# A change to a kernel

A Trainium2 kernel in Tile. Each change is traced through the code before it is run; then its result is given, and at the end why.

## The inputs

The reference program's inputs, by name, type and shape:

~~~text
L0_attn_x: float32 [2, 2048, 256]
L0_attn_Wi: float32 [1024, 256]
L0_attn_bi: float32 [1024]
L0_attn_conv_w: float32 [512, 1, 4]
L0_attn_conv_b: float32 [512]
L0_attn_Wdt: float32 [512, 32]
L0_attn_bdt: float32 [512]
L0_attn_A_log: float32 [512, 16]
L0_attn_Bm: float32 [512, 16]
L0_attn_Cm: float32 [512, 16]
L0_attn_Dv: float32 [512]
L0_attn_Wo: float32 [256, 512]
L0_attn_bo: float32 [256]
L0_ffn_W1: float32 [8, 1024, 256]
L0_ffn_b1: float32 [8, 1024]
L0_ffn_W2: float32 [8, 256, 1024]
L0_ffn_b2: float32 [8, 256]
~~~

## The kernel

This version passes the check below.

~~~python
from contextlib import ExitStack
import concourse.bass as bass
import concourse.tile as tile
from concourse import mybir
from concourse.masks import make_identity
from concourse._compat import with_exitstack
F32 = mybir.dt.float32
AF = mybir.ActivationFunctionType
ALU = mybir.AluOpType
AX = mybir.AxisListType
P = 128
DM = 256
DI = 512
NS = 16
NK = 4
RK = 32
G = 8
INTER = 1024
TB = 1024
NB = 4
NJ = TB // P
GT = 4
NQ = DI // P
NJ2 = 2
NPAIR = 8
HC = 64
NM = 4
NH = DM // P
NO = INTER // P
CH = 512
EPS = 1e-5
LA = 3
LN_EXP = "natural_log_exp_and_others"
ORDER = [(0, 0), (0, 1), (1, 0), (1, 1), (0, 2), (0, 3), (1, 2), (1, 3)]
NPOS = len(ORDER)
PER = NPAIR * NPOS
C_BI, C_CW, C_CB, C_BDT, C_AL, C_BM, C_CM, C_DV = 0, 8, 24, 28, 32, 96, 160, 224
C_END = 228
@with_exitstack
def macaron_kernel(ctx: ExitStack, tc: tile.TileContext, x, wi_t, wo_t, wdt_t, par, w1, w2_t, b1, b2, bo, out):
    nc = tc.nc
    V, S, T, GP = nc.vector, nc.scalar, nc.tensor, nc.gpsimd
    const = ctx.enter_context(tc.tile_pool(name="const", bufs=1))
    wpool = ctx.enter_context(tc.tile_pool(name="wpool", bufs=2))
    p1 = ctx.enter_context(tc.tile_pool(name="p1", bufs=1))
    p2 = ctx.enter_context(tc.tile_pool(name="p2", bufs=2))
    p3 = ctx.enter_context(tc.tile_pool(name="p3", bufs=3))
    p4 = ctx.enter_context(tc.tile_pool(name="p4", bufs=4))
    p5 = ctx.enter_context(tc.tile_pool(name="p5", bufs=5))
    p8 = ctx.enter_context(tc.tile_pool(name="p8", bufs=8))
    ps_y = ctx.enter_context(tc.tile_pool(name="ps_y", bufs=1, space=bass.MemoryType.PSUM))
    ps_v = ctx.enter_context(tc.tile_pool(name="ps_v", bufs=2, space=bass.MemoryType.PSUM))
    ps = ctx.enter_context(tc.tile_pool(name="ps", bufs=3, space=bass.MemoryType.PSUM))
    ctx.enter_context(tc.manual_schedule())
    def softplus(o, i, bias):
        return S.activation(o, i, AF.Softplus, bias=bias)
    def bank(name):
        return ps.tile([P, CH], F32, tag="ps", name=name)
    S.preload_act_table_set(LN_EXP)
    x_t, w_sb = {}, {}
    def load_x(s, h):
        x_t[s, h] = p4.tile([P, GT, DM], F32, tag="x", name=f"x_{s}_{h}")
        r0 = s * TB + h * CH
        nc.sync.dma_start(x_t[s, h], x[r0 : r0 + CH, :].rearrange("(j p) d -> p j d", p=P))
    def load_w(g, k):
        w1v = w1[g].rearrange("(p oc) h -> p oc h", p=P)
        w2v = w2_t[g].rearrange("(p oc) h -> p oc h", p=P)
        a = wpool.tile([P, NO // 2, DM], F32, tag="w1", name=f"w1_{g}_{k}")
        b = wpool.tile([P, NO // 2, DM], F32, tag="w2", name=f"w2_{g}_{k}")
        nc.sync.dma_start(a, w1v[:, k * NO // 2 : (k + 1) * NO // 2, :])
        nc.sync.dma_start(b, w2v[:, k * NO // 2 : (k + 1) * NO // 2, :])
        w_sb[g, k] = (a, b)
    load_x(0, 0)
    for k in range(2):
        load_w(0, k)
    load_x(0, 1)
    par_p = const.tile([P, NJ2, C_AL], F32, name="par_p")
    par_all = p1.tile([P, 4, 3 * NQ * NS], F32, tag="xi", name="par_all")
    for n in range(4):
        S.dma_start(par_all[n * 32 : (n + 1) * 32], par[:, C_AL:C_DV].rearrange("(b c) a -> c b a", b=4))
    dv_sb = const.tile([P, NQ], F32, name="dv_sb")
    S.dma_start(dv_sb, par[:, C_DV:C_END])
    for i in range(NJ2):
        for h in range(2):
            S.dma_start(par_p[h * HC : (h + 1) * HC, i, :], par[i * HC : (i + 1) * HC, :C_AL])
    par_g = const.tile([P, 3, NQ, 4, NM], F32, name="par_g")
    for n in range(4):
        r = slice(n * 32, (n + 1) * 32)
        for b in range(4):
            V.tensor_copy(
                par_g[r, :, :, b, :],
                par_all[r, b, :].rearrange("p (t q n m) -> p t q n m", t=3, q=NQ, n=4)[:, :, :, n, :],
            )
    a_log, b_g, c_g = (par_g[:, t].rearrange("p q b m -> p (q b m)") for t in range(3))
    def pair_par(c, width, j, k=0):
        c += (j // NJ2) * width + k
        return par_p[:, j % NJ2, c : c + 1]
    b1_sb = const.tile([P, G * NO], F32, name="b1_sb")
    S.dma_start(b1_sb, b1.rearrange("p g o -> p (g o)"))
    wi_sb = const.tile([P, NH, 2 * DI], F32, name="wi_sb")
    S.dma_start(wi_sb, wi_t.rearrange("(hh p) d -> p hh d", p=P))
    wdt_sb = const.tile([P, DI], F32, name="wdt_sb")
    wo_sb = const.tile([P, NPAIR, DM], F32, name="wo_sb")
    for h in range(2):
        S.dma_start(wdt_sb[h * HC : h * HC + RK, :], wdt_t)
    def load_wo():
        for h in range(2):
            nc.sync.dma_start(wo_sb[h * HC : (h + 1) * HC, :, :], wo_t.rearrange("(j c) m -> c j m", c=HC))
    ident = const.tile([P, P], F32, name="ident")
    make_identity(nc, ident)
    mean_w = const.tile([P, P], F32, name="mean_w")
    GP.memset(mean_w, 1.0 / DI)
    sel_half = const.tile([P, P], F32, name="sel_half")
    GP.memset(sel_half, 0.0)
    for r in (0, 32, 64, 96):
        GP.memset(sel_half[r : r + 1, :], 0.5)
    nc.sync.dma_start(sel_half[1:2, :], sel_half[0:1, :])
    b1_pad = const.tile([P, 2, NO, 32], F32, name="b1_pad")
    GP.memset(b1_pad, 0.0)
    bo_all = const.tile([P, 1, DM], F32, name="bo_all")
    S.dma_start(bo_all[:, 0, :], bo.to_broadcast((P, DM)))
    halo = const.tile([HC, NQ, NJ2, NK - 1], F32, name="halo")
    state = const.tile([P, NPAIR * 2 * NM], F32, name="state")
    neg_a = const.tile([P, NPAIR * 2 * NM], F32, name="neg_a")
    S.activation(neg_a, a_log, AF.Exp)
    V.tensor_scalar_mul(neg_a, neg_a, -1.0)
    sel_rep = const.tile([P, P], F32, name="sel_rep")
    sel32 = sel_rep[:, 0:32]
    GP.tensor_tensor(sel32, ident[:, 0:32], ident[:, 32:64], ALU.add)
    for b in range(2, 4):
        GP.tensor_tensor(sel32, sel32, ident[:, b * 32 : (b + 1) * 32], ALU.add)
    for b in range(1, 4):
        GP.tensor_copy(sel_rep[:, b * 32 : (b + 1) * 32], sel32)
    wy = const.tile([P, NPAIR * 2 * NM, 32], F32, name="wy")
    for i in range(NPAIR * 2 * NM):
        GP.tensor_scalar(
            wy[:, i, :], sel32, c_g[:, i : i + 1], b_g[:, i : i + 1],
            ALU.mult, ALU.mult,
        )
    dv_mean = const.tile([P, 1], F32, name="dv_mean")
    pt = bank("pt_dv")
    T.matmul(pt[:, :NQ], lhsT=mean_w, rhs=dv_sb, start=True, stop=True)
    V.tensor_reduce(dv_mean, pt[:, :NQ], AX.X, ALU.add)
    wc, bc, held_row, held_wc = {}, {}, {}, {}
    def combine(g, k, hh):
        if (k, hh) == (0, 0):
            held_wc[g] = bank(f"pwc_{g}")
        pt = held_wc[g]
        a, b = w_sb[g, k]
        for oc in range(NO // 2):
            T.matmul(
                pt[:, hh * DM : (hh + 1) * DM], lhsT=a[:, oc, hh * P : (hh + 1) * P], rhs=b[:, oc, :],
                start=(k == 0 and oc == 0), stop=(k == 1 and oc == NO // 2 - 1),
            )
    def combined(g):
        wc[g] = p4.tile([P, NH, DM], F32, tag="wc", name=f"wc_{g}")
        S.activation(wc[g].rearrange("p a b -> p (a b)"), held_wc.pop(g), AF.Copy, scale=0.5)
    def pad_bias(g):
        GP.tensor_copy(b1_pad[:, g % 2, :, 0], b1_sb[:, g * NO : (g + 1) * NO])
    def bias_pe(g):
        pt = bank(f"pbc_{g}")
        for oc in range(NO):
            k = oc % 4
            T.matmul(
                pt[k * 32 : (k + 1) * 32, :DM], lhsT=b1_pad[:, g % 2, oc, :], rhs=w_sb[g, oc // 4][1][:, k, :],
                start=(oc < 4), stop=(oc >= 4), tile_position=(0, k * 32),
            )
        held_row[g] = pt
    def bias_act(g):
        row = p1.tile([P, DM], F32, tag="brow", name=f"brow_{g}")
        S.copy(row, held_row[g][:, :DM])
        nc.sync.dma_start(row[1:2, :], b2[g : g + 1, :])
        held_row[g] = row
    def spread_pe(g):
        pt = bank(f"pbs_{g}")
        T.matmul(pt[:, :DM], lhsT=sel_half, rhs=held_row[g], start=True, stop=True)
        held_row[g] = pt
    def spread_act(g):
        bc[g] = p4.tile([P, 1, DM], F32, tag="bc", name=f"bc_{g}")
        S.copy(bc[g][:, 0, :], held_row.pop(g)[:, :DM])
    class Norm:
        def __init__(self, xs, dst, name):
            self.xs, self.dst, self.name, self.xn, self.pt = xs, dst, name, {}, {}
        def tile(self, tag, shape):
            return p2.tile([P, *shape], F32, tag=tag, name=f"{tag}_{self.name}")
        def stats(self):
            st, self.mv = self.tile("st", [GT, 6]), self.tile("mv", [GT, 2])
            for j in range(GT):
                V.bn_stats(st[:, j, :], self.xs[:, j, :])
            for j in range(GT):
                V.bn_aggr(self.mv[:, j, :], st[:, j, :])
            self.ve = self.tile("ve", [GT])
            V.tensor_scalar_add(self.ve, self.mv[:, :, 1], EPS)
        def rough(self):
            self.ex = self.tile("ex", [GT])
            S.activation(self.ex, self.ve, AF.Ln)
            S.activation(self.ex, self.ex, AF.Exp, scale=-0.5)
        def newton(self):
            ex, ve = self.ex, self.ve
            V.tensor_tensor(ve, ve, ex, ALU.mult)
            V.scalar_tensor_tensor(ve, ve, -0.5, ex, ALU.mult, ALU.mult)
            self.rs, self.nm = self.tile("rs", [GT]), self.tile("nm", [GT])
            V.scalar_tensor_tensor(self.rs, ve, 1.5, ex, ALU.add, ALU.mult)
            V.scalar_tensor_tensor(self.nm, self.mv[:, :, 0], -1.0, self.rs, ALU.mult, ALU.mult)
        def normalise(self, pair, eng):
            self.xn[pair] = p2.tile([P, 2, DM], F32, tag="xn", name=f"xn_{self.name}_{pair}")
            for k in range(2):
                j = 2 * pair + k
                o, i, sc, sh = self.xn[pair][:, k, :], self.xs[:, j, :], self.rs[:, j : j + 1], self.nm[:, j : j + 1]
                if eng is S:
                    S.activation(o, i, AF.Identity, bias=sh, scale=sc)
                else:
                    eng.tensor_scalar(o, i, sc, sh, ALU.mult, ALU.add)
        def turn_pe(self, pair):
            pt = self.pt[pair] = bank(f"ptr_{self.name}_{pair}")
            for hh in range(NH):
                for k in range(2):
                    c = hh * DM + k * P
                    T.transpose(pt[:, c : c + P], self.xn[pair][:, k, hh * P : (hh + 1) * P], ident)
        def turn_act(self, pair):
            S.copy(self.dst(pair), self.pt.pop(pair).rearrange("p (a b) -> p a b", a=NH))
    class Ffn(Norm):
        def __init__(self, s, h, name):
            self.g, self.xt = 2 * s + h, {}
            super().__init__(x_t[s, h], self.place, f"{name}_{s}_{h}")
        def place(self, pair):
            self.xt[pair] = p2.tile([P, NH, 2 * P], F32, tag="xnt", name=f"xnt_{self.name}_{pair}")
            return self.xt[pair]
        def bias(self, eng):
            eng.tensor_tensor(self.xs, self.xs, bc[self.g].to_broadcast((P, GT, DM)), ALU.add)
        def product(self, pair):
            pt = self.pt[pair] = bank(f"pf_{self.name}_{pair}")
            for k in range(2):
                for hh in range(NH):
                    T.matmul(pt[:, k * DM : (k + 1) * DM], lhsT=self.xt[pair][:, hh, k * P : (k + 1) * P],
                             rhs=wc[self.g][:, hh, :], start=(hh == 0), stop=(hh == NH - 1))
        def add(self, pair):
            part = self.xs[:, 2 * pair : 2 * pair + 2, :]
            V.tensor_tensor(part, self.pt.pop(pair).rearrange("p (a b) -> p a b", a=2), part, ALU.add)
    xn2t = {}
    class Second(Norm):
        def __init__(self, s, h):
            self.s, self.h = s, h
            super().__init__(x_t[s, h], self.place, f"l2_{s}_{h}")
        def place(self, pair):
            key = self.s, self.h
            if key not in xn2t:
                xn2t[key] = p3.tile([P, NH, CH], F32, tag="xn2t", name=f"xn2t_{self.s}_{self.h}")
            return xn2t[key][:, :, pair * 2 * P : (pair + 1) * 2 * P]
        def newton(self):
            super().newton()
            self.sc, self.sb = self.tile("sc", [GT]), self.tile("sb", [GT])
            V.tensor_scalar(self.sc, self.rs, dv_mean, 1.0, ALU.mult, ALU.add)
            V.tensor_scalar_mul(self.sb, self.nm, dv_mean)
        def residual(self):
            for j in range(GT):
                GP.tensor_scalar(self.xs[:, j, :], self.xs[:, j, :], self.sc[:, j : j + 1], self.sb[:, j : j + 1],
                                 ALU.mult, ALU.add)
        def residual_bias(self):
            GP.tensor_tensor(self.xs, self.xs, bo_all.to_broadcast((P, GT, DM)), ALU.add)
    dts, reps, vs, zs, v_sb = {}, {}, {}, {}, {}
    class Prepare:
        def __init__(self, s, q):
            self.s, self.q, self.n, self.pt = s, q, f"{s}_{q}", {}
        def project(self, k, name):
            pt = bank(f"{name}_{self.n}_{k}")
            for hh in range(NH):
                for h in range(2):
                    T.matmul(pt[h * HC : (h + 1) * HC, :], lhsT=wi_sb[:, hh, k : k + HC],
                             rhs=xn2t[self.s, h][:, hh, :], start=(hh == 0), stop=(hh == NH - 1))
            return pt
        def pair(self, i):
            return NJ2 * self.q + i
        def inner_pe(self, i):
            self.pt[i] = self.project(self.pair(i) * HC, "pxi")
        def inner_act(self, i):
            if i == 0:
                self.xi = p1.tile([P, NJ2, NK - 1 + CH], F32, tag="xi", name=f"xi_{self.n}")
                if self.s % 2 == 0:
                    GP.memset(self.xi[:HC, :, : NK - 1], 0.0)
                else:
                    GP.tensor_copy(self.xi[:HC, :, : NK - 1], halo[:, self.q, :, :])
            S.activation(self.xi[:, i, NK - 1 :], self.pt.pop(i), AF.Identity, bias=pair_par(C_BI, 1, self.pair(i)))
        def edges(self):
            nc.sync.dma_start(self.xi[HC:, :, : NK - 1], self.xi[:HC, :, CH:])
            if self.s % 2 == 0:
                nc.sync.dma_start(halo[:, self.q, :, :], self.xi[HC:, :, CH:])
        def centre(self):
            self.u = p1.tile([P, NJ2, CH], F32, tag="u", name=f"u_{self.n}")
            for i in range(NJ2):
                S.activation(self.u[:, i, :], self.xi[:, i, NK - 1 :], AF.Identity, bias=pair_par(C_CB, 1, self.pair(i)),
                             scale=pair_par(C_CW, NK, self.pair(i), NK - 1))
        def tap(self, k):
            for i in range(NJ2):
                tap = p1.tile([P, CH], F32, tag="tap", name=f"tap_{self.n}_{k}_{i}")
                GP.tensor_scalar(tap, self.xi[:, i, k : k + CH], pair_par(C_CW, NK, self.pair(i), k), 0.0,
                                 ALU.mult, ALU.add)
                GP.tensor_tensor(self.u[:, i, :], self.u[:, i, :], tap, ALU.add)
        def tap_dve(self, k):
            for i in range(NJ2):
                V.scalar_tensor_tensor(self.u[:, i, :], self.xi[:, i, k : k + CH], pair_par(C_CW, NK, self.pair(i), k),
                                       self.u[:, i, :], ALU.mult, ALU.add)
        def dt_pe(self, j):
            pt = self.pt["dt", j] = bank(f"pdt_{self.s}_{j}")
            for h in range(2):
                r = slice(h * HC, h * HC + RK)
                T.matmul(pt[h * HC : (h + 1) * HC, :], lhsT=wdt_sb[r, j * HC : (j + 1) * HC],
                         rhs=self.xi[r, 0, NK - 1 :], start=True, stop=True)
        def dt_act(self, j):
            dts[self.s, j] = p8.tile([P, CH], F32, tag="dt", name=f"dt_{self.s}_{j}")
            softplus(dts[self.s, j], self.pt.pop(("dt", j)), pair_par(C_BDT, 1, j))
        def exp_table(self):
            S.preload_act_table_set(LN_EXP)
        def gate_pe(self, i):
            self.pt["z", i] = self.project(DI + self.pair(i) * HC, "pz")
        def silu(self):
            S.activation(self.u, self.u, AF.Silu)
            zs[self.s, self.q] = p5.tile([P, NJ2, CH], F32, tag="z", name=f"z_{self.n}")
            for i in range(NJ2):
                S.activation(zs[self.s, self.q][:, i, :], self.pt.pop(("z", i)), AF.Silu,
                             bias=pair_par(C_BI + NQ, 1, self.pair(i)))
            self.exp_table()
        def drive(self, eng):
            v_sb[self.s, self.q] = p1.tile([P, NJ2, CH], F32, tag="v", name=f"v_{self.n}")
            for i in range(NJ2):
                eng.tensor_tensor(v_sb[self.s, self.q][:, i, :], self.u[:, i, :], dts[self.s, self.pair(i)], ALU.mult)
    def spread_dt(s, j, k):
        t = p4.tile([P, TB], F32, tag="rep", name=f"rep_{s}_{j}_{k}")
        for n in range(4):
            for h in range(2):
                r = h * HC + k * 32
                nc.sync.dma_start(t[n * 32 : (n + 1) * 32, h * CH : (h + 1) * CH], dts[s, j][r : r + 32, :])
        reps[s, j, k] = t
    def spread_v(s, j, k):
        t = ps_v.tile([P, TB], F32, tag="v", name=f"pv_{s}_{j}_{k}")
        for h in range(2):
            r = slice(h * HC + k * 32, h * HC + (k + 1) * 32)
            T.matmul(t[:, h * CH : (h + 1) * CH], lhsT=sel_rep[r, :], rhs=v_sb[s, j // NJ2][r, j % NJ2, :],
                     start=True, stop=True)
        vs[s, j, k] = t
    def place_of(t):
        s, j = divmod(t // NPOS, NPAIR)
        k, m = ORDER[t % NPOS]
        return s, j, k, m, (j * 2 + k) * NM + m
    decs, gs, pys = {}, {}, {}
    def exponential(t):
        s, j, k, m, i = place_of(t)
        decs[t] = p4.tile([P, TB], F32, tag="dec", name=f"dec_{s}_{i}")
        S.activation(decs[t], reps[s, j, k], AF.Exp, scale=neg_a[:, i : i + 1])
    def scan(t):
        s, j, k, m, i = place_of(t)
        g = gs[k, m] = p5.tile([P, TB], F32, tag="g", name=f"g_{s}_{i}")
        V.tensor_tensor_scan(
            g, decs.pop(t), vs[s, j, k], 0.0 if s % 2 == 0 else state[:, i : i + 1], ALU.mult, ALU.add
        )
        if s % 2 == 0:
            GP.tensor_copy(state[:, i : i + 1], g[:, TB - 1 : TB])
    def output(s, j, m):
        if m == 0:
            pys[s, j] = ps_y.tile([P, CH], F32, tag="py", name=f"py_{s}_{j}")
        for h in range(2):
            for k in range(2):
                r = h * HC + k * 32
                T.matmul(pys[s, j][r : r + 32, :], lhsT=wy[:, (j * 2 + k) * NM + m, :],
                         rhs=gs[k, m][:, h * CH : (h + 1) * CH], start=(m == 0), stop=(m == NM - 1))
    def gated(s, j):
        z = zs[s, j // NJ2][:, j % NJ2, :]
        V.tensor_tensor(z, pys.pop((s, j)), z, ALU.mult)
    held_po = {}
    def project_out(s, pair, k):
        if k == 0:
            held_po[s, pair] = [bank(f"po_{s}_{h}_{pair}") for h in range(2)]
        c = (2 * pair + k) * P
        for j in range(NPAIR):
            for h in range(2):
                r = slice(h * HC, (h + 1) * HC)
                T.matmul(held_po[s, pair][h][:, k * DM : (k + 1) * DM], lhsT=zs[s, j // NJ2][r, j % NJ2, c : c + P],
                         rhs=wo_sb[r, j, :], start=(j == 0), stop=(j == NPAIR - 1))
    def add_out(s, pair, h):
        part = x_t[s, h][:, 2 * pair : 2 * pair + 2, :]
        V.tensor_tensor(part, held_po[s, pair][h].rearrange("p (a b) -> p a b", a=2), part, ALU.add)
    def store(s, h):
        r0 = s * TB + h * CH
        nc.sync.dma_start(out[r0 : r0 + CH, :].rearrange("(j p) d -> p j d", p=P), x_t[s, h])
    pad_bias(0)
    pad_bias(1)
    first = [Ffn(0, h, "f1") for h in range(2)]
    for f in first:
        f.stats()
        f.rough()
        f.newton()
        if f is first[0]:
            for pair in range(2):
                f.normalise(pair, (V, S)[pair])
                f.turn_pe(pair)
                f.turn_act(pair)
            for hh in range(2):
                for k in range(2):
                    combine(0, k, hh)
            combined(0)
            bias_pe(0)
            bias_act(0)
            for k in range(2):
                load_w(1, k)
    second = [Second(0, h) for h in range(2)]
    for f, l in zip(first, second):
        if f is first[1]:
            for hh in range(2):
                for k in range(2):
                    combine(1, k, hh)
            combined(1)
            bias_pe(1)
            bias_act(1)
            for pair in range(2):
                f.normalise(pair, (V, S)[pair])
                f.turn_pe(pair)
                f.turn_act(pair)
        for pair in range(2):
            f.product(pair)
        spread_pe(f.g)
        spread_act(f.g)
        f.bias(V)
        for pair in range(2):
            f.add(pair)
        l.stats()
        l.rough()
        l.newton()
        for pair in range(2):
            l.normalise(pair, (V, S)[pair])
        for pair in range(2):
            l.turn_pe(pair)
            l.turn_act(pair)
    begin = Prepare(0, 0)
    for i in range(NJ2):
        begin.inner_pe(i)
        begin.inner_act(i)
    begin.edges()
    begin.centre()
    for j in range(NJ2):
        begin.dt_pe(j)
        begin.dt_act(j)
    for i in range(NJ2):
        begin.gate_pe(i)
    for k in (2, 1, 0):
        begin.tap_dve(k)
    begin.silu()
    for k in range(2):
        spread_dt(0, 0, k)
    begin.drive(V)
    for k in range(2):
        spread_v(0, 0, k)
    for l in second:
        l.residual()
        l.residual_bias()
    load_wo()
    for k in range(2):
        load_w(2, k)
    plan = {}
    def at(t, fn, *a):
        plan.setdefault(t, []).append(lambda: fn(*a))
    def put(t, make, *steps):
        box = []
        at(t, lambda: box.append(make()))
        for d, method, *a in steps:
            at(t + d, lambda method=method, a=a: getattr(box[0], method)(*a))
    def put_ffn(t, s, h, name):
        put(t, lambda: Ffn(s, h, name), (0, "stats"), (2, "rough"), (2, "newton"),
            (3, "normalise", 0, GP), (3, "normalise", 1, GP), (4, "bias", GP),
            (4, "turn_pe", 0), (5, "turn_act", 0), (5, "turn_pe", 1), (6, "turn_act", 1),
            (6, "product", 0), (7, "add", 0), (7, "product", 1), (8, "add", 1))
    def put_second(t, s, h):
        put(t, lambda: Second(s, h), (0, "stats"), (2, "rough"), (2, "newton"),
            (3, "normalise", 0, GP), (3, "normalise", 1, GP), (5, "residual"), (6, "residual_bias"),
            (4, "turn_pe", 0), (5, "turn_act", 0), (5, "turn_pe", 1), (6, "turn_act", 1))
    def put_prepare(t, s, q):
        steps = [(0, "inner_pe", 0), (1, "inner_act", 0), (1, "inner_pe", 1), (2, "inner_act", 1), (2, "edges"),
                 (3, "centre"), (4, "tap", 2), (5, "tap", 1), (7, "tap", 0),
                 (9, "gate_pe", 0), (9, "gate_pe", 1), (10, "silu"), (11, "drive", GP)]
        if q == 0:
            for j in range(NPAIR):
                d = 3 if j < NPAIR // 2 else 6
                steps += [(d, "dt_pe", j), (d, "dt_act", j)] + ([(d, "exp_table")] if j % 4 == 3 else [])
        put(t, lambda: Prepare(s, q), *steps)
    for j in range(NJ2, NPAIR):
        at(0 if j < 5 else 1, begin.dt_pe, j)
        at(0 if j < 5 else 1, begin.dt_act, j)
        if j in (4, 7):
            at(0 if j < 5 else 1, begin.exp_table)
    for s in range(NB):
        b = s * PER
        for j in range(NPAIR):
            t = b + j * NPOS
            nxt = (s, j + 1) if j + 1 < NPAIR else (s + 1, 0)
            if nxt[0] < NB:
                for k in range(2):
                    at(t + (3 if (s, j) == (0, 0) else 0), spread_dt, *nxt, k)
            at(t + NPOS + 1, gated, s, j)
        for q in range(NQ):
            if q + 1 < NQ:
                put_prepare(b + q * 2 * NPOS, s, q + 1)
            elif s + 1 < NB:
                put_prepare(b + q * 2 * NPOS, s + 1, 0)
        e = b + PER
        for pair in range(2):
            for k in range(2):
                at(e + 3 + 3 * pair + k, project_out, s, pair, k)
            for h in range(2):
                at(e + 5 + 3 * pair, add_out, s, pair, h)
        if s + 1 < NB:
            for h in range(2):
                put_ffn(e + 9 + 4 * h, s, h, "f3")
                at(e + 18 + 4 * h, store, s, h)
            g = 2 * s + 2
            for h in range(2):
                if s == 0:
                    at(b + 3 + h, load_x, 1, h)
                else:
                    at(b + 20 + 4 * h, load_x, s + 1, h)
                for hh in range(2):
                    for k in range(2):
                        at(b + 19 + 6 * h + 2 * hh + k, combine, g + h, k, hh)
                at(b + 18 + 6 * h, pad_bias, g + h)
                at(b + 23 + 6 * h, combined, g + h)
                at(b + 23 + 6 * h, bias_pe, g + h)
                at(b + 24 + 6 * h, bias_act, g + h)
                at(b + 26 + 6 * h, spread_pe, g + h)
                at(b + 27 + 6 * h, spread_act, g + h)
                if g + h + 1 < G:
                    for k in range(2):
                        at(b + 24 + 6 * h, load_w, g + h + 1, k)
                put_ffn(b + 25 + 6 * h, s + 1, h, "f1")
                put_second(b + 34 + 6 * h, s + 1, h)
    end = NB * PER
    for t in range(LA):
        exponential(t)
    for t in range(end):
        s, j, k, m, _ = place_of(t)
        if t + LA < end:
            exponential(t + LA)
        scan(t)
        pos = t % NPOS
        if pos in (5, 7) and t + NPOS - pos < end:
            ns, nj = divmod(t // NPOS + 1, NPAIR)
            spread_v(ns, nj, k)
        for fn in plan.pop(t, []):
            fn()
        if k == 1:
            output(s, j, m)
    for t in sorted(plan):
        for fn in plan[t]:
            fn()
    last = [Ffn(NB - 1, h, "f3") for h in range(2)]
    for f in last:
        f.stats()
        f.rough()
        f.newton()
        for pair in range(2):
            f.normalise(pair, (V, S)[pair])
        f.bias(GP)
        for pair in range(2):
            f.turn_pe(pair)
            f.turn_act(pair)
    for h, f in enumerate(last):
        for pair in range(2):
            f.product(pair)
            f.add(pair)
        store(NB - 1, h)
def kernel(**inputs):
    import numpy as np
    import concourse.bacc as bacc
    from concourse.bass_utils import run_bass_kernel_spmd
    a = {k: np.asarray(v) for k, v in inputs.items()}
    f = {k[3:]: v for k, v in a.items()}
    def channels(v):
        v = v.reshape(-1, P, *v.shape[1:])
        return np.swapaxes(v, 0, 1).reshape(P, -1)
    c = np.ascontiguousarray
    par = np.concatenate(
        [channels(f[k]) for k in (
            "attn_bi", "attn_conv_w", "attn_conv_b", "attn_bdt", "attn_A_log", "attn_Bm", "attn_Cm", "attn_Dv")],
        axis=1,
    )
    arrays = {
        "x": c(f["attn_x"].reshape(NB * TB, DM)),
        "wi_t": c(f["attn_Wi"].T),
        "wo_t": c(f["attn_Wo"].T),
        "wdt_t": c(f["attn_Wdt"].T),
        "par": c(par),
        "w1": c(f["ffn_W1"]),
        "w2_t": c(f["ffn_W2"].transpose(0, 2, 1)),
        "b1": c(f["ffn_b1"].reshape(G, P, NO).transpose(1, 0, 2)),
        "b2": c(f["ffn_b2"]),
        "bo": c(f["attn_bo"].reshape(1, DM)),
    }
    nc = bacc.Bacc("TRN2", target_bir_lowering=False, num_devices=1)
    args = [
        nc.dram_tensor(f"in_{name}", v.shape, mybir.dt.from_np(v.dtype), kind="ExternalInput").ap()
        for name, v in arrays.items()
    ]
    out = nc.dram_tensor("out_0", (NB * TB, DM), F32, kind="ExternalOutput").ap()
    with tile.TileContext(nc) as tc:
        macaron_kernel(tc, *args, out)
    r = run_bass_kernel_spmd(nc, [{f"in_{k}": v for k, v in arrays.items()}], core_ids=[0])
    return r.results[0]["out_0"].reshape(2, 2048, DM)
~~~

## The check

Each version is built for the chip and then run in the instruction-level simulator with its race detector on. The run must end, and the outputs must be finite and agree with the reference within bounds. A version can fail by a data race, a semaphore race, a deadlock, NaN or inf, wrong values, a read of memory that it has not written, or a refusal by the build. The simulator fills memory that was never written with NaN and refuses most reads of bytes that still belong to an earlier tile. Tile gives a tile its slot at its first write; tiles of one tag take their slots in the order in which the code first writes them, while other ready work may be reordered; a deadlock over slots is found when the kernel is built.

## Change 1, to the kernel above

~~~diff
--- before.py
+++ after.py
@@ -467,7 +467,7 @@
         put(t, lambda: Ffn(s, h, name), (0, "stats"), (2, "rough"), (2, "newton"),
             (3, "normalise", 0, GP), (3, "normalise", 1, GP), (4, "bias", GP),
             (4, "turn_pe", 0), (5, "turn_act", 0), (5, "turn_pe", 1), (6, "turn_act", 1),
-            (6, "product", 0), (7, "add", 0), (7, "product", 1), (8, "add", 1))
+            (7, "product", 0), (9, "add", 0), (8, "product", 1), (10, "add", 1))
     def put_second(t, s, h):
         put(t, lambda: Second(s, h), (0, "stats"), (2, "rough"), (2, "newton"),
             (3, "normalise", 0, GP), (3, "normalise", 1, GP), (5, "residual"), (6, "residual_bias"),
@@ -503,13 +503,13 @@
         e = b + PER
         for pair in range(2):
             for k in range(2):
-                at(e + 3 + 3 * pair + k, project_out, s, pair, k)
+                at(e + 3 + 4 * pair + k, project_out, s, pair, k)
             for h in range(2):
-                at(e + 5 + 3 * pair, add_out, s, pair, h)
+                at(e + 7 + 4 * pair, add_out, s, pair, h)
         if s + 1 < NB:
             for h in range(2):
-                put_ffn(e + 9 + 4 * h, s, h, "f3")
-                at(e + 18 + 4 * h, store, s, h)
+                put_ffn(e + 12 + 4 * h, s, h, "f3")
+                at(e + 23 + 4 * h, store, s, h)
             g = 2 * s + 2
             for h in range(2):
                 if s == 0:
~~~

### Trace

1. Hunks, no judgement.
   - `put_ffn`: products move from 6/7 to 7/8 and adds from 7/8 to 9/10. This serves both "f1" and "f3" and touches "ps" banks (3 slots), "xnt" and "x" tiles.
   - Output projection: pair 1 starts at e+7 instead of e+6; `add_out` moves from e+5/e+8 to e+7/e+11. It touches `held_po` banks.
   - "f3" starts at e+12+4h (was e+9+4h); `store` is at e+23+4h (was e+18+4h). It touches the "x" tag (4 slots), "wc" and "bc".

2. `add` against `store`. The last f3 add for h=0 is at e+12+10 = e+22, and the store is at e+23. For h=1 the add is at e+26 and the store at e+27. For f1, put at b+25, the last add is at b+35, while `put_second` at b+34 does its "stats" at offset 0. Is the statistic now taken before the add? V executes `bn_stats` over `self.xs` at b+34, where adds now fall at b+34 (pair 0) and b+35 (pair 1). Before the change they fell at b+32 and b+33.

3. That is a value fault. `Second.stats` at b+34 reads all four j of `x_t[s+1, 0]`, while `add` for pair 1, with columns j=2,3, comes later in code at b+35. For pair 0 at b+34, `put_ffn` is registered before `put_second`, so its add comes first. For h=1, f1 is put at b+31, with adds at b+40 and b+41, and the second norm's stats are at b+40: the same shape. Dependencies follow code order, so the statistic for tokens in j=2,3 would miss the first FFN's product. The result would be finite and wrong, if the run gets that far.

4. "ps" banks around the projection. Pair 0 holds two banks from e+3 to `add_out` at e+7. Pair 1's `project_out` at the same e+7 is registered after those adds, so two banks pass on. They stay held until e+11. `gate_pe` 0 and 1 at e+9 want two more, four against three slots. Does PE then wait on itself? The second `pz` waits for S's read of the first `pz` in `silu` at e+10 or for V's `add_out` at e+11, whichever frees a bank first. V's scans at e+10 and e+11 use decs issued by S at e+7 and e+8, before `silu` at e+10, and the `spread_v` issued at e+7. Their "g" slots come from e+5 and e+6, read by outputs at e+7 and e+6. V therefore reaches e+11 and frees the banks: a stall, no cycle.

5. "zs" (5 slots). `zs[s+1,1]` is first written at e+10 and takes the slot of `zs[s,0]`, last read by `project_out` at e+8. This is ordered correctly. "wc": `combined` at b+23+6h takes the slot last read by the f3 product at b+20+4h, so 20<23 and 24<29. "bc": the f3 bias at b+16+4h precedes b+27+6h. Both close.

6. "x" slots. `load_x` is at `b + 20 + 4 * h` for s≥1, unchanged. Take s=1, b=64: `load_x(2, 0)` is at t=84. Tiles x_0_0, x_0_1, x_1_0, x_1_1 fill the four slots, so x_2_0 needs that of x_0_0. The last accesses of x_0_0 are f3 (e=64): adds at 85 and 86, store at 87. Previously the store was at 82, before 84.

7. Can the load wait harmlessly? Both are `nc.sync.dma_start`, the load is written first, and `tc.manual_schedule()` is entered for the whole kernel, so its written order is taken as the engine's order. The load at 84 waits for the release of x_0_0, which needs the store at 87 behind it on the same queue. That closes a cycle. h=1 repeats it: load at 88, store at 91. The s=2 trip gives load 148 against store 151. The s=0 trip loads at 3 and 4 with free slots and is unaffected.

8. Ranking. The slot cycle of step 7 is met when the kernel is built, at the first steady trip, before any value exists. The early statistics of step 3 would give finite wrong values only if the schedule let the store pass the load; how `manual_schedule` treats that is not printed, which leaves wrong values as the second possibility. The forecast is a deadlock over the "x" slots.

Verdict before the run: it deadlocks (chance of passing: 2 in 100).

### Result

The version deadlocked.

~~~text
DeadlockException: Deadlock detected!
Tile x_2_0_2301 (needed by I-2302, InstDMACopy from kernel.py::64) is waiting for a slot of tag 'x' of pool 'p4' (bufs=4); all of that tag's slots are held by x_0_0_91, x_0_1_101, x_1_0_712, x_1_1_729.
Tile dec_1_30_2476 (needed by I-2477, InstActivation from kernel.py::349) is waiting for a slot of tag 'dec' of pool 'p4' (bufs=4); all of that tag's slots are held by dec_1_26_2422, dec_1_27_2455, dec_1_28_2347, dec_1_29_2381.
If the tiles on a line above must be live at the same time, raise bufs= for their tag or give some of them another tag.
  line 601, in kernel: with tile.TileContext(nc) as tc:
~~~

## Trying a fix

Step 7: `x_2_0_2301` needs the slot of `x_0_0_91`, released by the store at 87, behind the load at 84. The tag "x" has bufs=4; the "dec" line is likely a consequence. Loads must follow stores. Step 3 also stands: second-norm statistics must follow the last add.

~~~diff
--- before.py
+++ after.py
@@ -516,5 +516,5 @@
                     at(b + 3 + h, load_x, 1, h)
                 else:
-                    at(b + 20 + 4 * h, load_x, s + 1, h)
+                    at(b + 24 + 4 * h, load_x, s + 1, h)
                 for hh in range(2):
                     for k in range(2):
@@ -530,5 +530,5 @@
                         at(b + 24 + 6 * h, load_w, g + h + 1, k)
                 put_ffn(b + 25 + 6 * h, s + 1, h, "f1")
-                put_second(b + 34 + 6 * h, s + 1, h)
+                put_second(b + 35 + 6 * h, s + 1, h)
     end = NB * PER
     for t in range(LA):
~~~

Stores at b+23 and b+27 now precede loads at b+24 and b+28, ahead of stats at b+25 and b+31. Second stats at b+35 and b+41 are registered after the adds there. The last `turn_act` falls at b+47, before `inner_pe` at b+48. The risk is the three "ps" banks: at b+25 `combine` waits for the add or for `silu` at b+26, whichever frees a bank first, and the inputs of both need no later PE work. A pass is expected. Chance of passing: 88 in 100.

The patched version passed the check.

The run confirms that the two moved lines together build and give right values in the simulator; the patched version was not run on a chip. It cures the cycle and keeps every delay of the change. It gives up lead time: `load_x` comes one position before the first-norm statistics for h=0 and three for h=1, instead of five and seven. Neither moved line was tested alone: the message bears out the `load_x` line, while for the `put_second` line only the code order speaks.

## Why change 1 failed

A tile in a full tag gets its slot only after the last use of the tile that holds it. When that last use is a `store` on the queue that also carries the waiting load, and `tc.manual_schedule()` fixes that queue's order as written, the store has to be written first. Both are `nc.sync.dma_start` under `tc.manual_schedule()`. In the passing kernel the stores at 82 and 86 came before the loads at 84 and 88.

The second rule was not run as a fault: `stats` has to come in code after the last `add` on its tile, as it did with adds at b+32 and b+33 before b+34.

On a chip. The build stops while the instructions are being ordered, so no program exists and nothing reaches a chip.

The trace in hindsight. Step 6, with step 7, decided it, and both hold. Step 7 took the written order as the queue order from `tc.manual_schedule()`, whose body is not printed; the message supports that. Step 8 left open whether the store might pass the load; the result says it did not. The early statistics of step 3 were never run: the build stopped first, and the patched version puts `stats` at b+35 and b+41, after the adds registered there.

To carry over. When a scheduled change delays the last use or store of a tile in a full tag, compare its place with that of the load that takes the same slot, for the first trip where the tag is full: the load must not stand ahead of it on one queue, nor hold it back through a chain of waits over several queues; also check that delayed adds still precede the next reader of the tile.
